# A change to a kernel

A Trainium2 kernel in raw Bass. Each change is traced through the code before it is run; then its result is given, and at the end why.

## The inputs

From the reference program:

~~~python
kernel_name = 'mk_macaron_d1_jaxref_r8_b0f5b7'
~~~

The reference program's inputs, by name, type and shape:

~~~text
L0_attn_x: float32 [16, 256, 128]
L0_attn_W_attn: float32 [128, 384]
L0_attn_b_attn: float32 [384]
L0_attn_W_proj: float32 [128, 128]
L0_attn_b_proj: float32 [128]
L0_ffn_Wg: float32 [16, 128]
L0_ffn_bg: float32 [16]
L0_ffn_Wgu: float32 [16, 128, 256]
L0_ffn_bgu: float32 [16, 256]
L0_ffn_Wd: float32 [16, 128, 128]
L0_ffn_bd: float32 [16, 128]
~~~

## The kernel

This version passes the check below. Parts that the changes do not touch are left out, as marked.

~~~python
from contextlib import ExitStack
import numpy as np
import concourse.bass as bass
from concourse import mybir
F32 = mybir.dt.float32
F32R = mybir.dt.float32r
BF16 = mybir.dt.bfloat16
I32 = mybir.dt.int32
U32 = mybir.dt.uint32
ALU = mybir.AluOpType
ACT = mybir.ActivationFunctionType
AX = mybir.AxisListType
P = 128
B, T, C = 16, 256, 128
N = B * T
NT = N // P
QUAD = 4
# ... lines 18 to 20 left out
E, TOPK, F = 16, 2, 128
ROW = C + 1
REGION = N + P
TILES = N * TOPK // P + E
UNROLL = 8
DUOS = UNROLL // 2
TURNS = TILES // UNROLL
ALPHA, LIMIT, EPS = 1.702, 7.0, 1e-5
ROUND = 1.5 * 2.0 ** 23
EW = 2 * F + C
# ... lines 31 to 33 left out
GRP = 4
QT = T // P
HALF = P // 2
PARTS = HALF // D
ROWS_V = HALF + D
SLOTS = 4
UNITS = SLOTS * GRP
TURNS_A = B // SLOTS
K_ID, K_TRI = 0, 128
# ... lines 43 to 50 left out
def shape_constants():
# ... lines 52 to 56 left out
    k[:, K_EW:K_EW + E] = np.arange(E) * EW
# ... lines 58 to 72 left out
class Chain:
    def __init__(self, eng, sem):
        self.eng, self.sem, self.count, self.turns = eng, sem, 0, 0
    def mark(self, ins):
        ins.then_inc(self.sem, 1)
        self.count += 1
        return self.count + self.turns
    def wait(self, value=None):
        self.eng.wait_ge(self.sem, self.count + self.turns if value is None else value)
    def begin(self, turn, per_turn):
        self.start, self.per_turn = self.count, per_turn
        self.turns = turn * per_turn
    def end(self, turns):
        assert self.count - self.start == self.per_turn, (self.count - self.start, self.per_turn)
        self.count = self.start + turns * self.per_turn
        self.turns = 0
def build_block(nc, x, w_g, b_g, w_gu, w_d, b_gu, b_d, b_attn, b_proj, w_attn, w_proj, konst, out):
    ctx = ExitStack()
    with ctx:
        def sb(name, shape, dt=F32):
            return ctx.enter_context(nc.sbuf_tensor(name, shape, dt))
        def sem(name):
            return ctx.enter_context(nc.semaphore(name))
        banks = ctx.enter_context(nc.psum_tensor("banks", [P, 8, 512], F32))
        bank = [banks[:, i, :] for i in range(8)]
        rows_dram = nc.dram_tensor("rows_by_expert", (P + E * REGION, ROW), F32, kind="Internal").ap()
        stack_dram = [[nc.dram_tensor(f"{n}_by_part{i}", (P, PARTS, QUAD * P), BF16, kind="Internal").ap() for i in range(2)] for n in "qk"]
        results_dram = nc.dram_tensor("results_by_token", ((N * TOPK + TILES * P), C), F32, kind="Internal").ap()
        xs = sb("x_resident", [P, QT + NT, C])
        xr = xs[:, QT:, :]
        kc = sb("konst_sb", [P, K_W])
        ident = kc[:, K_ID:K_ID + P]
        tri = sb("tri", [P, P], BF16)
        ones = sb("ones", [P, P], BF16)
        utri = sb("utri", [E, 2 * E], BF16)
        wg = sb("wg", [P, E])
        bg = sb("bg", [P, E])
        w_all = sb("w_experts", [P, E * EW])
        zeros = sb("zeros", [P, ROW])
        NB = E + 1
        bias_in = sb("bias_in", [NB, EW])
# ... lines 114 to 120 stand in the diff
        mv = sb("mv", [P, NT, 2])
        veps = sb("veps", [P, NT])
        rstd = sb("rstd", [P, NT])
        neghalf = sb("neghalf", [P, NT])
        xnT = sb("xnT", [P, 2, QUAD * P])
# ... lines 126 to 149 left out
        tabc = sb("tabc", [P, 2], I32)
        zrow = sb("zrow", [E, 1], I32)
        tab = sb("tab", [1, 2 * TILES + E], I32)
        xt = sb("xt", [P, UNROLL, ROW])
        goes_to = sb("goes_to", [P, UNROLL], I32)
# ... lines 155 to 161 stand in the diff
        w_out = sb("w_proj_sb", [P, C])
        bqk = sb("bqk", [P, 2])
        identb = sb("identb", [P, P], BF16)
        mask_q = sb("mask_q", [P, P], BF16)
        mask_k = sb("mask_k", [P, P], BF16)
# ... lines 167 to 173 left out
        parts = [sb(f"{n}_parts", [P, 3, QUAD * P], BF16) for n in "qk"]
        rest = [buf.rearrange("p a n f -> p (a n f)") for buf in (sig, upc)]
        stack = [sb(f"{n}_stack", [P, SLOTS // 2, H // 2, QUAD * P], BF16) for n in "qk"]
        mraw = sb("mraw", [P, QT, GRP])
        mrest = sb("mrest", [P, QT, GRP])
# ... lines 179 to 191 stand in the diff
            return f == 1 and q < MERGED
        def rows_of(f, q):
            return row_bufs[q % BUFS] if merged(f, q) else rows[:, QUAD * q:QUAD * q + QUAD, :, :]
        def xnT_of(f, q):
            return xT.rearrange("p a c -> p (a c)") if merged(f, q) else xnT[:, q % 2, :]
# ... lines 197 to 203 left out
        def read_until(s):
            return sum(2 * q + first <= s for q in range(MERGED) for first in (3, 5))
        last_results = vz.rearrange("p a w -> p (a w)")[:, 0:NT * TOPK * C].rearrange("p (n c) -> p n c", n=NT)
# ... lines 207 to 210 left out
        s_setup = sem("s_setup")
# ... lines 212 to 228 left out
        s_tab = sem("s_tab")
# ... lines 230 to 232 left out
        s_wts = sem("s_wts")
        s_xt = [sem(f"s_xt{i}") for i in range(UNROLL)]
        s_xTp = sem("s_xTp")
        s_goes = sem("s_goes")
        s_xT = sem("s_xT")
# ... lines 238 to 245 stand in the diff
        s_got = [sem(f"s_got{i}") for i in range(NQ)]
        s_comb = sem("s_comb")
        s_out = sem("s_out")
        s_watt = sem("s_watt")
        s_asetup = sem("s_asetup")
# ... lines 251 to 285 left out
        PAIRS = TILES // 2
        block = ctx.enter_context(nc.Block())
        def stack_all(sp):
            def stack_pair(turn, half):
                x = turn * 2 + half
                first = isinstance(x, int)
                scored = None if first else sp.snap(x * 8 - 8)
                for which in range(2):
                    sp.wait_ge(a_low[which], x + 1)
                    if which == 0 and not first:
                        sp.wait_ge(a_st, scored)
                    src, dst = parts[which], stack_dram[which][half]
                    if which == 0:
# ... lines 299 to 305 left out
                for which in range(2):
                    sp.wait_ge(a_spread[which], x * 48 + 48)
                    sp.dma_start(stack[which][:, half, :, :], stack_dram[which][half].rearrange("(m r) p t -> (r p) m t", m=H // 2)).then_inc(a_stack[half], 16)
            for half in range(2):
                stack_pair(0, half)
            with sp.Fori(1, TURNS_A) as t:
                for half in range(2):
                    stack_pair(t, half)
        def zero_tiles(eng, half):
            with eng.Fori(0, E // 8) as e:
                for r in registers(nc, eng, tab[0:1, bass.ds(e * 4 + (2 * TILES + half * E // 2), 4)], E * REGION):
                    eng.dma_start(rows_dram[bass.ds(r, P), :], zeros[:, :]).then_inc(s_zero, 16)
        @block.sync
        def _(sp):
# ... lines 320 to 325 left out
            sp.dma_start(bias_in[0:E, 0:2 * F], b_gu).then_inc(s_bias3, 16)
            sp.dma_start(bias_in[0:E, 2 * F:EW], b_d).then_inc(s_bias3, 16)
            sp.dma_start(bias_in[E:NB, 0:C], b_attn[2:3, :]).then_inc(s_bias3, 16)
            sp.dma_start(bias_in[E:NB, C:2 * C], b_proj).then_inc(s_bias3, 16)
            sp.dma_start(bias_in[E:NB, 2 * C:EW], b_proj).then_inc(s_bias3, 16)
# ... lines 331 to 337 stand in the diff
            sp.dma_start(w_out[:, :], w_proj).then_inc(s_watt, 16)
            for i in range(2):
                sp.dma_start(bqk[:, i:i + 1], b_attn[i:i + 1, :].rearrange("a c -> c a")).then_inc(s_watt, 16)
            for f in range(2):
                if f == 1:
                    stack_all(sp)
                sp.wait_ge(s_ends, f + 1)
                sp.dma_start(tab[0:1, 2 * TILES:2 * TILES + E], zrow[:, :]).then_inc(s_tab_ends, 16)
# ... lines 346 to 352 left out
                for k in range(2):
                    sp.dma_start(tab[0:1, k * TILES:(k + 1) * TILES], tabc[0:TILES, k:k + 1]).then_inc(s_tab, 16)
                sp.wait_ge(s_tab, 32 * (f + 1))
# ... lines 356 to 360 left out
                def rows_of_tiles(turn, u):
                    return registers(nc, sp, tab[0:1, bass.ds(turn * UNROLL + (TILES + u), 4)], E * REGION)
                def load_tile(r, u):
                    sp.dma_start(xt[:, u, :], rows_dram[bass.ds(r, P), :]).then_inc(s_xt[u], 16)
                for u in range(0, UNROLL, 4):
                    for i, r in enumerate(rows_of_tiles(0, u)):
                        load_tile(r, u + i)
                with sp.Fori(1, TURNS) as t:
                    for k in range(DUOS):
                        sp.wait_ge(s_goes, t * DUOS + (k + 1 - DUOS) + f * PAIRS)
# ... lines 371 to 374 left out
            for k in range(DUOS):
                sp.wait_ge(s_store[k], 32 * TURNS * 2)
            for q in range(1, NQ, 2):
                sp.dma_start(last_results[:, q * QUAD:(q + 1) * QUAD, :], results_t[:, q * QUAD:(q + 1) * QUAD, :]).then_inc(s_got[q], 16)
            for q in range(NQ):
                sp.wait_ge(s_comb, q + 1)
                sp.dma_start(out_t[:, QUAD * q:QUAD * q + QUAD, :], xr[:, QUAD * q:QUAD * q + QUAD, :]).then_inc(s_out, 16)
            sp.wait_ge(s_out, 16 * NQ)
        @block.gpsimd
# ... lines 384 to 389 stand in the diff
                    def load_results(x):
                        pool.dma_start(a_yg.rearrange("p (n k) c -> p n (k c)", n=QUAD), results_t[:, bass.ds(x * QUAD, QUAD), :]).then_inc(a_got, 16)
                    def root_of_pair(x):
                        pool.wait_ge(a_veps, x)
                        nc.gpsimd.tensor_tensor(a_rs[:, :], a_ve[:, :], neghalf[:, 0:QUAD], ALU.pow).then_inc(a_rstd, 1)
                    def parts_of_pair(x):
                        for which in range(2):
                            pool.wait_ge(s_pool, 2)
                            pool.wait_ge(a_rest[which], x)
                            nc.gpsimd.tensor_copy(parts[which][:, 1, :], rest[which][:, :]).then_inc(a_mid, 1)
                            pool.wait_ge(a_mid, x * 2 + (which - 3))
                            nc.gpsimd.tensor_tensor(parts[which][:, 2, :], rest[which][:, :], parts[which][:, 1, :],
                                                    ALU.subtract).then_inc(a_low[which], 1)
# ... lines 403 to 406 left out
                    with pool.Fori(2, B // 2) as x:
# ... lines 408 to 417 left out
                def scatter(q):
                    pool.wait_ge(s_pos, f * NQ + q + 1)
                    pool.wait_ge(s_copy, f * NQ + q + 1)
                    for i in range(QUAD):
                        for k in range(TOPK):
                            c = (QUAD * q + i) * TOPK + k
                            pool.indirect_dma_start(
                                out=rows_dram, out_offset=bass.IndirectOffsetOnAxis(ap=posi[:, c:c + 1], axis=0),
# ... lines 426 to 445 left out
                with pool.Fori(f * TURNS + 1, (f + 1) * TURNS + 1) as t:
                    for k in range(DUOS):
                        pool.wait_ge(s_pool, 2)
                        pool.wait_ge(s_ysb[k], t)
                        for i in range(2):
                            pool.indirect_dma_start(
                                out=results_dram, out_offset=bass.IndirectOffsetOnAxis(ap=goes_to[:, 2 * k + i:2 * k + i + 1], axis=0),
                                in_=ysb[:, k, i, :], in_offset=None).then_inc(s_store[k], 16)
                for k in range(DUOS):
                    pool.wait_ge(s_store[k], 32 * TURNS * (f + 1))
        def attention_scalar(act, router):
            def evac_xT(x):
                act.wait_ge(a_Tp, x + 1)
                nc.scalar.activation(xaT[:, :], bank[7][:, :], ACT.Identity).then_inc(a_xT, 1)
            def high(which, x):
                act.wait_ge(a_made[which], x + 1)
                beyond_first(act, a_spread[which], x * 48)
                nc.scalar.activation(parts[which][:, 0, :], bank[7][:, :], ACT.Identity, bias=bqk[:, which:which + 1]).then_inc(a_high[which], 1)
            def evac_v(x, half):
                act.wait_ge(a_v, x + 1)
                to = vz[:, half * 2 * QT * GRP:(half + 1) * 2 * QT * GRP, :].rearrange("p a (j w) -> p a j w", j=GRP)
                nc.scalar.activation(to[:, :, :, 0:D], bank[7][:, :].rearrange("p (a j d) -> p a j d", j=GRP, d=D), ACT.Identity).then_inc(a_vs, 1)
            def evac_max(t, s):
                n = t * UNITS + s
                act.wait_ge(a_mTp, n + 1)
                beyond_first(act, a_st, n - 1)
                nc.scalar.activation(mT[:, s % 2, :], bank[7][0:3 * GRP, 0:QT * P], ACT.Identity, scale=-1.0).then_inc(a_mT, 1)
            def exp(t, s):
                n = t * UNITS + s
                act.wait_ge(a_st, n + 1)
                nc.scalar.activation(pT[:, s % 2, :],
                                     banks[:, 3:6, :].rearrange("p a q -> p (a q)"), ACT.Exp, scale=SCALE).then_inc(a_exp, 1)
            def evac_sums(b):
                act.wait_ge(a_pv, (b + 1) * GRP)
                act.wait_ge(a_y, b * 2 + 2)
                nc.scalar.activation(ysum[:, :], bank[6][:, :], ACT.Identity).then_inc(a_ysum, 1)
# ... lines 482 to 508 left out
        def _(act):
            for f in range(2):
                def copy_rows(q):
                    act.wait_ge(s_xn, f * NQ + q + 1)
                    nc.scalar.activation(rows_of(f, q)[:, :, 1, 0:C], rows_of(f, q)[:, :, 0, 0:C], ACT.Identity).then_inc(s_copy, 1)
                def evac_xn(q):
# ... lines 515 to 519 left out
                    nc.scalar.activation(xnT_of(f, q), bank[7] if merged(f, q) else bank[q % 2], ACT.Identity).then_inc(s_xnT, 1)
                def router(t, s):
                    if isinstance(t, int) and t == TURNS_A - 1:
# ... lines 523 to 530 left out
                    evac_xn(q)
                act.wait_ge(s_mask, (f + 1) * NQ)
                nc.scalar.activation(wts[:, 0, :], gap[:, :], ACT.Sigmoid).then_inc(s_wts, 1)
                nc.scalar.activation(wts[:, 1, :], gap[:, :], ACT.Sigmoid, scale=-1.0).then_inc(s_wts, 1)
                act.wait_ge(s_tab_ends, 16 * (f + 1))
                if f == 0:
# ... lines 537 to 562 stand in the diff
                act.dma_start(last_results[:, q * QUAD:(q + 1) * QUAD, :], results_t[:, q * QUAD:(q + 1) * QUAD, :]).then_inc(s_got[q], 16)
        def attention_vector(dve, ch, router):
            def row(x, i):
                return xr[:, bass.ds(x * QUAD + i, 1), :].rearrange("p a c -> p (a c)")
            def combine(x):
                dve.wait_ge(a_got, (x + 1) * 16)
                for k in range(TOPK):
                    for i in range(QUAD):
                        last = nc.vector.scalar_tensor_tensor(out=row(x, i), in0=a_yg[:, TOPK * i + k, :], scalar=wts[:, k, bass.ds(x * QUAD + i, 1)],
                                                              in1=row(x, i), op0=ALU.mult, op1=ALU.add)
                        if k < TOPK - 1:
                            ch.mark(last)
                    if k < TOPK - 1:
                        ch.wait()
                last.then_inc(a_comb, 1)
            def settle():
                ch.wait()
                ch.mark(nc.vector.memset(spare[:, :], 0.0))
            def stats(x):
# ... lines 582 to 588 left out
                ch.wait()
                nc.vector.tensor_scalar(a_ve[:, :], a_mv[:, :, 1], EPS, None, ALU.add).then_inc(a_veps, 1)
            def normalise(x):
                dve.wait_ge(a_rstd, x + 1)
                beyond_first(dve, a_Tp, x)
                for i in range(QUAD):
                    last = nc.vector.tensor_scalar(xa[:, i, :], row(x, i), a_mv[:, i, 0:1], a_rs[:, i:i + 1], ALU.subtract, ALU.mult)
                last.then_inc(a_xn, 1)
            def split_rest(which, x):
                dve.wait_ge(a_high[which], x + 1)
                beyond_first(dve, a_low[which], x)
                nc.vector.scalar_tensor_tensor(out=rest[which][:, :], in0=bank[7][:, :], scalar=bqk[:, which:which + 1],
                                               in1=parts[which][:, 0, :], op0=ALU.add, op1=ALU.subtract).then_inc(a_rest[which], 1)
            def row_max(t, s):
                n = t * UNITS + s
                dve.wait_ge(a_s, n + 1)
                beyond_first(dve, a_mTp, n)
                ch.mark(nc.vector.tensor_reduce(mraw[:, 0, :], bank[0][:, :].rearrange("p (g k) -> p g k", g=GRP), AX.X, ALU.max))
                ch.mark(nc.vector.tensor_reduce(mraw[:, 1, :], banks[:, 1:3, :].rearrange("p a (g k) -> p (a g) k", g=2), AX.X, ALU.max))
                ch.wait()
                ch.mark(nc.vector.tensor_copy(mparts[:, :, 0, :], mraw[:, :, :]))
                ch.wait()
                ch.mark(nc.vector.tensor_tensor(mrest[:, :, :], mraw[:, :, :], mparts[:, :, 0, :], ALU.subtract))
                ch.wait()
                ch.mark(nc.vector.tensor_copy(mparts[:, :, 1, :], mrest[:, :, :]))
                ch.wait()
                nc.vector.tensor_tensor(mparts[:, :, 2, :], mrest[:, :, :], mparts[:, :, 1, :], ALU.subtract).then_inc(a_max, 1)
            def divide(b, half):
# ... lines 617 to 620 left out
                ch.wait()
                for i in range(2):
                    g, r = 2 * half + i, i * HALF
                    last = nc.vector.tensor_tensor(yT[g * 32:(g + 1) * 32, :], ysum[r:r + 32, c], rsum[r + 32:r + 64, c], ALU.mult)
                last.then_inc(a_y, 1)
            def add_attention(b):
                dve.wait_ge(a_proj, b + 2)
                rows = xs[:, bass.ds((b + 1) * QT, QT), :].rearrange("p n c -> p (n c)")
                nc.vector.tensor_tensor(rows, bank[7][:, 0:QT * C], rows, ALU.add).then_inc(a_x2, 1)
            for x in range(2):
# ... lines 631 to 633 left out
                if x == 0:
                    for which in range(2):
                        split_rest(which, 0)
                        dve.wait_ge(a_rest[which], 1)
                        ch.mark(nc.vector.tensor_copy(parts[which][:, 1, :], rest[which][:, :]))
                        ch.wait()
                        nc.vector.tensor_tensor(parts[which][:, 2, :], rest[which][:, :], parts[which][:, 1, :],
                                                ALU.subtract).then_inc(a_low[which], 1)
            row_max(0, 0)
            row_max(0, 1)
            def unit(t, s):
# ... lines 645 to 655 left out
                if steps.add is not None:
                    add_attention(steps.add)
# ... lines 658 to 666 left out
            add_attention(B - 1)
        @block.vector
        def _(dve):
            ch = Chain(dve, s_vec)
            def setup():
# ... lines 672 to 677 stand in the diff
                nc.vector.tensor_copy(mask_q[:, :], kc[:, K_MQ:K_MQ + P]).then_inc(s_asetup, 1)
                nc.vector.tensor_copy(mask_k[:, :], kc[:, K_MK:K_MK + P]).then_inc(s_asetup, 1)
                nc.vector.memset(zeros[:, C:ROW], float(2 * (N * TOPK + TILES * P))).then_inc(s_number, 1)
                nc.vector.memset(ysum[:, :], 1.0).then_inc(a_ysum, 1)
                nc.vector.memset(xs[:, 0:QT, :], 0.0).then_inc(s_asetup, 1)
                nc.vector.tensor_copy(select[:, :, :].rearrange("p a k -> p (a k)"), kc[0:3 * GRP, K_SEL:K_SEL + GRP * P]).then_inc(s_asetup, 1)
            for f in range(2):
                def stats(q):
# ... lines 686 to 691 left out
                    ch.wait()
                    for t in range(QUAD * q, QUAD * q + QUAD):
                        ch.mark(nc.vector.bn_aggr(mv[:, t, :], st6[:, t, :]))
                def variances(q0, q1):
                    ch.wait()
                    ts = slice(QUAD * q0, QUAD * q1)
                    nc.vector.tensor_scalar(veps[:, ts], mv[:, ts, 1], EPS, None, ALU.add).then_inc(s_veps, 1)
                def normalise(q):
                    if merged(f, q) and q >= BUFS:
                        dve.wait_ge(s_buf[q % BUFS], 16 * QUAD * TOPK * (q // BUFS))
                    nc.vector.tensor_copy(rows_of(f, q)[:, :, :, C], kc[:, K_NUM + q * QUAD * TOPK:K_NUM + (q + 1) * QUAD * TOPK].rearrange(
                        "p (n k) -> p n k", k=TOPK)).then_inc(s_number, 1)
                    dve.wait_ge(s_rstd, q // 2 + 3 if f == 1 else 1 if q < EARLY else 2)
                    for t in range(QUAD * q, QUAD * q + QUAD):
                        last = nc.vector.tensor_scalar(rows_of(f, q)[:, t - QUAD * q, 0, 0:C], xr[:, t, :], mv[:, t, 0:1], rstd[:, t:t + 1],
                                                       ALU.subtract, ALU.mult)
                    last.then_inc(s_xn, 1)
# ... lines 709 to 715 left out
                def after_read(q, what):
                    if merged(f, q):
                        dve.wait_ge(s_read, reads[what, q])
                    else:
                        ch.wait()
                def read_logits(q):
                    dve.wait_ge(s_logit, f * NQ + q + 1)
                    read(q, "logits", nc.vector.tensor_tensor(lg[:, q, :, :], logits_bank(f, q).rearrange("p (n e) -> p n e", n=QUAD),
                                                              bg[:, :].unsqueeze(1).to_broadcast([P, QUAD, E]), ALU.add))
                def top2(q):
# ... lines 726 to 729 left out
                    ch.wait()
# ... lines 731 to 733 left out
                    ch.wait()
                    ch.mark(nc.vector.tensor_copy(mif[:, ts, :], mi[:, ts, 0:TOPK]))
                    ch.wait()
# ... lines 737 to 740 left out
                    ch.wait()
                    ch.mark(nc.vector.tensor_tensor(mask[:, ts, :], oh[:, ts, 0, :], oh[:, ts, 1, :], ALU.add))
                    ch.wait()
                    ch.mark(nc.vector.tensor_reduce(msum[:, q, :], mask[:, ts, :].rearrange("p n e -> p e n"), AX.X, ALU.add))
                    ch.wait()
                    nc.vector.tensor_tensor(macc[:, q + 1, :], macc[:, q, :], msum[:, q, :], ALU.add).then_inc(s_mask, 1)
                def read_ranks(q):
                    dve.wait_ge(s_rank, f * NQ + q + 1)
                    read(q, "ranks", nc.vector.tensor_tensor(rank[:, q, :, :], ranks_bank(f, q).rearrange("p (n e) -> p n e", n=QUAD),
                                                             kc[:, K_BASE:K_BASE + E].unsqueeze(1).to_broadcast([P, QUAD, E]), ALU.add))
                def positions(q):
                    after_read(q, "ranks")
                    for k in range(TOPK):
                        ch.mark(nc.vector.tensor_tensor(
                            rsel[:, q, :, :].rearrange("p (n k) e -> p n k e", k=TOPK)[:, :, k, :],
                            oh[:, QUAD * q:QUAD * q + QUAD, k, :], rank[:, q, :, :], ALU.mult))
                    ch.wait()
                    cs = slice(QUAD * TOPK * q, QUAD * TOPK * (q + 1))
                    ch.mark(nc.vector.tensor_reduce(posf[:, cs], rsel[:, q, :, :], AX.X, ALU.add))
                    ch.wait()
                    nc.vector.tensor_copy(posi[:, cs], posf[:, cs]).then_inc(s_pos, 1)
                def split_biases():
                    dve.wait_ge(s_bias3, 80)
                    ch.mark(nc.vector.tensor_copy(bias_hi[:, :], bias_in[:, :]))
                    ch.wait()
                    ch.mark(nc.vector.tensor_tensor(bias_in[:, :], bias_in[:, :], bias_hi[:, :], ALU.subtract))
                    ch.wait()
                    ch.mark(nc.vector.tensor_copy(bias_mid[:, :], bias_in[:, :]))
                    ch.wait()
                    ch.mark(nc.vector.tensor_tensor(bias_in[:, :], bias_in[:, :], bias_mid[:, :], ALU.subtract))
                    ch.wait()
                    nc.vector.tensor_copy(bias_lo[:, :], bias_in[:, :]).then_inc(s_setup, 1)
                def router(t, s, before):
                    if not isinstance(t, int) or t < TURNS_A - 1:
# ... lines 775 to 829 left out
                nc.vector.tensor_scalar(zrow[:, :], bank[6][0:E, 0:1], kc[0:E, K_BASEP:K_BASEP + 1], None, ALU.add).then_inc(s_ends, 1)
                ch.mark(nc.vector.tensor_scalar(cnt[:, :], bank[6][0:E, 0:P], 1.0 / P, (P - 1.0) / P - 0.5 + 0.5 / P, ALU.mult, ALU.add))
                ch.wait()
                ch.mark(nc.vector.tensor_scalar(cntr[:, :], cnt[:, :], ROUND, None, ALU.add))
                ch.wait()
                nc.vector.tensor_scalar(ntile[:, :], cntr[:, :], -ROUND, None, ALU.add).then_inc(s_ntile, 1)
                dve.wait_ge(s_cum, f + 1)
                ch.mark(nc.vector.tensor_copy(cum[:, :], bank[7][:, 0:2 * E]))
                ch.wait()
                ch.mark(nc.vector.scalar_tensor_tensor(out=delta[:, :], in0=cum[:, E:2 * E], scalar=float(P),
                                                       in1=kc[:, K_BASE:K_BASE + E], op0=ALU.mult, op1=ALU.subtract))
                ch.mark(nc.vector.tensor_scalar(below[:, :], cum[:, :], kc[:, K_ROW:K_ROW + 1], None, ALU.is_le))
                ch.wait()
                ch.mark(nc.vector.tensor_tensor(hot[:, :], below[:, E:2 * E], below[:, 0:E], ALU.subtract))
                ch.mark(nc.vector.tensor_scalar(rowof[:, :], delta[:, :], -1.0, kc[:, K_ROW128:K_ROW128 + 1], ALU.mult, ALU.add))
                ch.wait()
                ch.mark(nc.vector.tensor_tensor(tmp2[:, 0, :], hot[:, :], kc[:, K_EW:K_EW + E], ALU.mult))
                ch.mark(nc.vector.tensor_tensor(tmp2[:, 1, :], hot[:, :], rowof[:, :], ALU.mult))
                ch.wait()
# ... lines 849 to 854 stand in the diff
                def gate(t, k):
                    n = t * DUOS + k + f * PAIRS
                    beyond_first(dve, s_store[k], (t + f * TURNS) * 32)
# ... lines 858 to 879 stand in the diff
                    dve.wait_ge(s_got[q], 16)
                    for k in range(TOPK):
                        for t in range(q * QUAD, (q + 1) * QUAD):
                            ins = nc.vector.scalar_tensor_tensor(out=xr[:, t, :], in0=last_results[:, t, k * C:(k + 1) * C],
                                                                 scalar=wts[:, k, t:t + 1], in1=xr[:, t, :], op0=ALU.mult, op1=ALU.add)
                            if k < TOPK - 1:
                                ch.mark(ins)
                        if k < TOPK - 1:
                            ch.wait()
                    ins.then_inc(s_comb, 1)
        def attention_tensor(pe, router):
            pe.wait_ge(s_watt, 64)
            pe.wait_ge(s_asetup, 5)
            def rows_T(x):
                pe.wait_ge(a_xn, x + 1)
                for i in range(QUAD):
                    last = nc.tensor.transpose(bank[7][:, i * P:(i + 1) * P], xa[:, i, :], ident)
                last.then_inc(a_Tp, 1)
            def project(which, x):
                if which == 0:
                    pe.wait_ge(a_xT, x + 1)
                nc.tensor.matmul(bank[7][:, :], w_in[:, which * C:(which + 1) * C], xaT[:, :], start=True, stop=True).then_inc(a_made[which], 1)
# ... lines 902 to 908 stand in the diff
                v, j = s // GRP, s % GRP
                r = j % 2 * HALF
                return slice(r, r + HALF), v // 2, 2 * g + j // 2, v % 2 * T
            def scores(t, s):
                n, v, j = t * UNITS + s, s // GRP, s % GRP
                if j == 0 and v % 2 == 0:
                    pe.wait_ge(a_stack[v // 2], (t + 1) * 32)
                beyond_first(pe, a_max, n)
# ... lines 917 to 926 left out
                for g in range(GRP):
                    r, pair, m, o = head(t, s, g)
                    for kt in range(QT):
                        c = g % 2 * T + kt * P
                        last = nc.tensor.matmul(bank[1 + g // 2][:, c:c + P], q[r, pair, m, o + P:o + T], k[r, pair, m, o + kt * P:o + (kt + 1) * P],
                                                start=False, stop=g % 2 == 1 and kt == 1)
                last.then_inc(a_s, 1)
            def max_T(t, s):
                n = t * UNITS + s
                pe.wait_ge(a_max, n + 1)
                for qt in range(QT):
                    last = nc.tensor.matmul(bank[7][0:3 * GRP, qt * P:(qt + 1) * P], mparts[:, qt, :, :].rearrange("p a g -> p (a g)"),
                                            identb[:, :], start=True, stop=True)
                last.then_inc(a_mTp, 1)
            def weights(t, s):
                n = t * UNITS + s
                pe.wait_ge(a_mT, n + 1)
                beyond_first(pe, a_exp, n)
# ... lines 945 to 957 left out
                for g in range(GRP):
                    r, pair, m, o = head(t, s, g)
                    last = nc.tensor.matmul(bank[5][:, g * P:(g + 1) * P], k[r, pair, m, o + P:o + T], q[r, pair, m, o + P:o + T],
                                            start=False, stop=g == GRP - 1)
                last.then_inc(a_st, 1)
            def weigh_values(t, s):
# ... lines 964 to 969 left out
                for g in range(GRP):
                    r, c = g % 2 * HALF, g // 2 * T
                    for kt in range(QT):
                        of_head = vz[:, (v * QT + kt) * GRP + g, j * HALF:(j + 1) * HALF]
                        w = pT[:, s % 2, g * T:(g + 1) * T] if kt == 0 else pT[:, s % 2, GRP * T + g * P:GRP * T + (g + 1) * P]
                        last = nc.tensor.matmul(bank[6][r:r + HALF, c + kt * P:c + T], of_head, w,
                                                start=j == 0 and g < 2 and kt == 0, stop=j == GRP - 1 and g >= 2 and kt == 1)
                last.then_inc(a_pv, 1)
            def project_out(b):
# ... lines 979 to 985 stand in the diff
            project(0, 0)
            pe.wait_ge(a_rest[0], 1)
            project(1, 0)
            pe.wait_ge(a_rest[1], 1)
            values(0)
# ... lines 991 to 1003 left out
            def last_turn(t):
                return isinstance(t, int) and t == TURNS_A - 1
# ... lines 1006 to 1012 left out
            def unit(t, s):
# ... lines 1014 to 1042 left out
                if last_turn(t) and any(router_step(s, first) is not None for first in (2, 3, 5)):
# ... lines 1044 to 1050 left out
        def _(pe):
            pe.wait_ge(s_const, 48)
            for f in range(2):
                def transposes(q):
# ... lines 1055 to 1058 left out
                    for i in range(QUAD):
                        last = nc.tensor.transpose(to[:, i * P:(i + 1) * P], rows_of(f, q)[:, i, 0, 0:C], ident)
                    last.then_inc(s_xnTp, 1)
                def logits(q):
                    pe.wait_ge(s_xnT, f * NQ + q + 1)
                    if q >= 2:
                        pe.wait_ge(s_mask, f * NQ + q - 1)
                    for i in range(QUAD):
                        last = nc.tensor.matmul(logits_bank(f, q)[:, i * E:(i + 1) * E], xnT_of(f, q)[:, i * P:(i + 1) * P], wg[:, :],
                                                start=True, stop=True)
# ... lines 1069 to 1075 stand in the diff
                    o = ranks_bank(f, q)
                    nc.tensor.matmul(o, tri[:, :], mask[:, QUAD * q:QUAD * q + QUAD, :].rearrange("p n e -> p (n e)"), start=True, stop=False)
                    for i in range(QUAD - 1):
                        n = QUAD - 1 - i
                        nc.tensor.matmul(o[:, (i + 1) * E:].rearrange("p (n e) -> p n e", n=n), ones[:, :],
                                         mask[:, QUAD * q + i, :].unsqueeze(1).to_broadcast([P, n, E]), start=False, stop=False)
                    nc.tensor.matmul(o.rearrange("p (n e) -> p n e", n=QUAD), ones[:, :],
# ... lines 1083 to 1093 left out
                    if q < NQ:
                        transposes(q)
                        logits(q)
                    if q > f * MERGED:
                        ranks(q - 1)
# ... lines 1099 to 1108 stand in the diff
                    if key not in held:
# ... lines 1110 to 1149 stand in the diff
        b = t * SLOTS + v
        last = isinstance(t, int) and t == TURNS_A - 1
        half = v // 2
        self.half = 1 - half
        def pair(ahead):
            x = t * 2 + half + ahead
            return x if not isinstance(x, int) or x < B // 2 else None
        self.scores_next = not last or s + 2 < UNITS
        self.max_next = not last or s + 1 < UNITS
        self.q = self.k = self.v = self.x = self.sums = self.project = None
        self.divide = self.add = self.combine = self.normalise = None
# ... lines 1161 to 1172 left out
        if j == 0 and (not isinstance(b, int) or b > 0):
# ... lines 1174 to 1176 left out
        if j == 3:
            self.project = self.add = b - 1
def after(t, s, ahead):
    return t + (s + ahead) // UNITS, (s + ahead) % UNITS
def attention_loop(eng, unit, chain):
    unit(0, 0)
    with eng.Fori(0, TURNS_A - 1) as t:
        if chain:
            chain[0].begin(t, chain[1])
        for s in range(1, UNITS + 1):
            unit(t, s)
    if chain:
        chain[0].end(TURNS_A - 1)
    for s in range(1, UNITS):
        unit(TURNS_A - 1, s)
ATT_CHAIN = 116
def registers(nc, eng, table, most):
    return nc.values_load_multi_w_load_instructions(table, engines=[eng.engine], min_val=0, max_val=most,
                                                    skip_runtime_bounds_check_because="the table is made on the chip")[1]
# ... lines 1196 to 1203 stand in the diff
            turn, k2 = t + pair // DUOS, pair % DUOS
            if isinstance(turn, int) and not from_turn <= turn < to_turn:
                continue
            step(turn, k2)
    def turn(t):
        for k in range(DUOS):
            slot(t, k, 0, TURNS)
# ... lines 1211 to 1218 stand in the diff
    import concourse.bacc as bacc
    from concourse.bass_utils import run_bass_kernel_spmd
    w = {k: np.asarray(v) for k, v in inputs.items()}
    parts = {
        "x": w["L0_attn_x"].reshape(N, C),
        "w_g": w["L0_ffn_Wg"].T,
        "b_g": w["L0_ffn_bg"],
        "w_gu": w["L0_ffn_Wgu"].reshape(E, C, F, 2).transpose(1, 0, 3, 2).reshape(C, E * 2 * F),
        "w_d": w["L0_ffn_Wd"].transpose(1, 0, 2).reshape(F, E * C),
        "b_gu": w["L0_ffn_bgu"].reshape(E, F, 2).transpose(0, 2, 1).reshape(E, 2 * F),
        "b_d": w["L0_ffn_bd"],
        "b_attn": w["L0_attn_b_attn"].reshape(3, C),
        "b_proj": w["L0_attn_b_proj"].reshape(1, C),
# ... lines 1232 to 1240 left out
    out = nc.dram_tensor("out", (N, C), F32, kind="ExternalOutput").ap()
# ... lines 1242 to 1244 left out
~~~

## The check

Each version is built for the chip and then run in the instruction-level simulator with its race detector on. The run must end, and the outputs must be finite and agree with the reference within bounds. A version can fail by a data race, a semaphore race, a deadlock, NaN or inf, wrong values, a read of memory that it has not written, or a refusal by the build. The simulator fills memory that was never written with NaN and refuses most reads of bytes that still belong to an earlier tile.

## Change 1, to the kernel above

~~~diff
--- before.py
+++ after.py
@@ -114,7 +114,7 @@
         bias_hi = sb("bias_hi", [NB, EW], BF16)
         bias_mid = sb("bias_mid", [NB, EW], BF16)
         bias_lo = sb("bias_lo", [NB, EW], BF16)
-        bias3 = sb("bias3", [3, NB * EW], BF16)
+        bias3 = sb("bias3", [P, NB * EW], BF16)
         vz = sb("values_spread", [P, SLOTS * QT * GRP, GRP * ROWS_V])
         rows = vz.rearrange("p a w -> p (a w)")[:, 0:NT * TOPK * ROW].rearrange("p (n k c) -> p n k c", n=NT, k=TOPK)
         st6 = sb("st6", [P, NT, 6])
@@ -155,7 +155,10 @@
         xT = sb("xT", [P, 2, 2 * P])
         sig = sb("sig", [P, 2, 2, F])
         upc = sb("upc", [P, 2, 2, F])
-        gT = sb("gT", [P, 2, 2 * P])
+        spare_rows = sb("row_buf", [P, QUAD * TOPK * ROW])
+        gT = spare_rows[:, 0:DUOS * 2 * P].rearrange("p (k f) -> p k f", k=DUOS)
+        spread = sb("spread", [P, P])
+        share = sb("share", [P, P], BF16)
         ysb_rows = sb("ysb", [P, QUAD * TOPK * ROW])
         ysb = ysb_rows[:, 0:UNROLL * C].rearrange("p (k i c) -> p k i c", k=DUOS, i=2)
         w_in = sb("w_attn_sb", [P, 3 * C])
@@ -179,13 +182,14 @@
         mparts = sb("mparts", [P, QT, 3, GRP], BF16)
         mT = sb("mT", [3 * GRP, 2, QT * P], BF16)
         pT = sb("pT", [P, 2, 3 * GRP * P])
+        w_tile = pT.rearrange("p a w -> p (a w)").rearrange("p (u w) -> p u w", u=UNROLL)
         ysum = sb("ysum", [P, QT * 2 * P])
         rsum = sb("rsum", [P, QT * 2 * P])
         yT = sb("yT", [P, QT * P])
         spare = sb("spare", [P, 1])
         yg_rows = sb("yg", [P, QUAD * TOPK, ROW])
         a_yg = yg_rows.rearrange("p n c -> p (n c)")[:, 0:QUAD * TOPK * C].rearrange("p (n c) -> p n c", c=C)
-        row_bufs = [buf.rearrange("p (n k) c -> p n k c", k=TOPK) for buf in (xt, yg_rows, sb("row_buf", [P, QUAD * TOPK, ROW]))]
+        row_bufs = [buf.rearrange("p (n k) c -> p n k c", k=TOPK) for buf in (xt, yg_rows, spare_rows.rearrange("p (n c) -> p n c", c=ROW))]
         row_bufs.append(ysb_rows.rearrange("p (n k c) -> p n k c", n=QUAD, k=TOPK))
         BUFS = len(row_bufs)
         def merged(f, q):
@@ -238,8 +242,10 @@
         s_gu = sem("s_gu")
         s_sig = sem("s_sig")
         s_gated = sem("s_gated")
-        s_gTp = sem("s_gTp")
-        s_gT = sem("s_gT")
+        s_bzero = sem("s_bzero")
+        s_fix = sem("s_fix")
+        s_fixed = sem("s_fixed")
+        s_w = sem("s_w")
         s_y = sem("s_y")
         s_ysb = [sem(f"s_ysb{k}") for k in range(DUOS)]
         s_store = [sem(f"s_store{k}") for k in range(DUOS)]
@@ -331,7 +337,8 @@
             w_of_expert = w_all.rearrange("p (e w) -> p e w", e=E)
             sp.dma_start(w_of_expert[:, :, 0:2 * F], w_gu.rearrange("p (e w) -> p e w", e=E)).then_inc(s_wexp, 16)
             sp.dma_start(w_of_expert[:, :, 2 * F:EW], w_d.rearrange("p (e w) -> p e w", e=E)).then_inc(s_wexp, 16)
-            sp.wait_ge(s_setup, 2)
+            sp.wait_ge(s_bzero, 1)
+            sp.wait_ge(s_setup, 4)
             for r, part in enumerate((bias_hi, bias_mid, bias_lo)):
                 sp.dma_start(bias3[r:r + 1, :].rearrange("a (e w) -> a e w", e=NB), part[:, :]).then_inc(s_bias3, 16)
             sp.dma_start(w_in[:, :], w_attn).then_inc(s_watt, 16)
@@ -384,6 +391,7 @@
         def _(pool):
             nc.gpsimd.memset(zeros[:, 0:C], 0.0).then_inc(s_pool, 1)
             nc.gpsimd.memset(neghalf[:, :], -0.5).then_inc(s_pool, 1)
+            nc.gpsimd.memset(bias3[:, :], 0.0).then_inc(s_bzero, 1)
             pool.wait_ge(s_pool, 2)
             for f in range(2):
                 if f == 1:
@@ -537,26 +545,29 @@
                     act.wait_ge(s_pool, 1)
                     act.wait_ge(s_number, 1)
                 zero_tiles(act, 1)
+                act.wait_ge(s_tab, 32 * (f + 1))
+                if f == 0:
+                    act.wait_ge(s_fixed, E // 2)
+                experts = {}
+                def copy_weights(t, k):
+                    n = t * DUOS + k + f * PAIRS
+                    key = (t if isinstance(t, int) else str(t), k // 2)
+                    if key not in experts:
+                        experts[key] = registers(nc, act, tab[0:1, bass.ds(t * UNROLL + k // 2 * 4, 4)], (E - 1) * EW)
+                    beyond_first(act, s_y, n - (DUOS - 1))
+                    for i in range(2):
+                        last = nc.scalar.activation(w_tile[:, 2 * k + i, :], w_all[:, bass.ds(experts[key][k % 2 * 2 + i], EW)], ACT.Identity)
+                    last.then_inc(s_w, 1)
                 def evac_x(t, k):
                     n = t * DUOS + k + f * PAIRS
                     act.wait_ge(s_xTp, n + 1)
-                    nc.scalar.activation(xT[:, k % 2, :], bank[k % 2][:, 0:2 * P], ACT.Identity).then_inc(s_xT, 1)
+                    nc.scalar.activation(xT[:, k % 2, :], bank[k % 2][:, 0:2 * P], ACT.Identity, bias=1.0).then_inc(s_xT, 1)
                 def sigmoid(t, k):
                     n = t * DUOS + k + f * PAIRS
                     act.wait_ge(s_gu, n + 1)
-                    nc.scalar.activation(sig[:, k % 2, :, :], bank[2 + k % 2][:, :].rearrange("p (n w) -> p n w", n=2)[:, :, 0:F],
+                    nc.scalar.activation(sig[:, k % 2, :, :].rearrange("p n f -> p (n f)"), bank[2 + k % 2][:, 0:2 * P],
                                          ACT.Sigmoid, scale=ALPHA).then_inc(s_sig, 1)
-                def evac_g(t, k):
-                    n = t * DUOS + k + f * PAIRS
-                    act.wait_ge(s_gTp, n + 1)
-                    nc.scalar.activation(gT[:, k % 2, :], bank[4 + k % 2][:, 0:2 * P], ACT.Identity).then_inc(s_gT, 1)
-                def evac_y(t, k):
-                    n = t * DUOS + k + f * PAIRS
-                    act.wait_ge(s_y, n + 1)
-                    beyond_first(act, s_store[k], (t + f * TURNS) * 32)
-                    nc.scalar.activation(ysb[:, k, :, :].rearrange("p n c -> p (n c)"), bank[6 + k % 2][:, 0:2 * P],
-                                         ACT.Identity).then_inc(s_ysb[k], 1)
-                expert_pipeline(act, evac_x, sigmoid, evac_g, evac_y)
+                expert_pipeline(act, (1, evac_x), (2, sigmoid), (0, copy_weights))
             for k in range(DUOS):
                 act.wait_ge(s_store[k], 32 * TURNS * 2)
             for q in range(0, NQ, 2):
@@ -672,6 +683,8 @@
                 dve.wait_ge(s_const, 48)
                 nc.vector.tensor_copy(tri[:, :], kc[:, K_TRI:K_TRI + P]).then_inc(s_setup, 1)
                 ch.mark(nc.vector.memset(ones[:, :], 1.0))
+                nc.vector.memset(spread[:, :], -1.0 / C).then_inc(s_setup, 1)
+                nc.vector.memset(share[:, :], 1.0 / C).then_inc(s_setup, 1)
                 ch.mark(nc.vector.tensor_copy(utri[:, :], kc[0:E, K_U:K_U + 2 * E]))
                 ch.mark(nc.vector.memset(macc[:, :, :], 0.0))
                 nc.vector.tensor_copy(identb[:, :], ident).then_inc(s_asetup, 1)
@@ -849,6 +862,12 @@
                 ch.mark(nc.vector.tensor_reduce(tabf[:, :], tmp2[:, :, :], AX.X, ALU.add))
                 ch.wait()
                 nc.vector.tensor_copy(tabc[:, :], tabf[:, :]).then_inc(s_table, 1)
+                if f == 0:
+                    w_of = w_all.rearrange("p (e w) -> p e w", e=E)
+                    for n in range(E // 2):
+                        dve.wait_ge(s_fix, n + 1)
+                        nc.vector.tensor_tensor(w_of[:, 2 * n:2 * n + 2, 0:2 * F], bank[n % 4].rearrange("p (n w) -> p n w", n=2),
+                                                w_of[:, 2 * n:2 * n + 2, 0:2 * F], ALU.add).then_inc(s_fixed, 1)
                 dve.wait_ge(s_wts, 2 * (f + 1))
                 ch.mark(nc.vector.tensor_scalar(wts[:, :, :], wts[:, :, :], 0.5, None, ALU.mult))
                 ch.wait()
@@ -858,22 +877,18 @@
                     dve.wait_ge(s_sig, n + 1)
                     nc.vector.tensor_tensor(goes_to[:, 2 * k:2 * k + 2], xt[:, 2 * k:2 * k + 2, C],
                                             kc[:, bass.ds(t * UNROLL + (K_NONE + 2 * k), 2)], ALU.min).then_inc(s_goes, 1)
-                    gu = bank[2 + k % 2][:, :].rearrange("p (n w) -> p n w", n=2)
-                    ch.mark(nc.vector.scalar_tensor_tensor(out=sig[:, k % 2, :, :], in0=gu[:, :, 0:F], scalar=LIMIT,
-                                                           in1=sig[:, k % 2, :, :], op0=ALU.min, op1=ALU.mult))
-                    ch.mark(nc.vector.tensor_scalar(upc[:, k % 2, :, :], gu[:, :, F:2 * F], LIMIT, -LIMIT, ALU.min, ALU.max))
-                    ch.wait()
-                    nc.vector.scalar_tensor_tensor(out=upc[:, k % 2, :, :], in0=upc[:, k % 2, :, :], scalar=1.0,
-                                                   in1=sig[:, k % 2, :, :], op0=ALU.add, op1=ALU.mult).then_inc(s_gated, 1)
-                ch.begin(0, 2 * DUOS)
-                for k in range(DUOS):
-                    gate(0, k)
-                ch.end(1)
-                with dve.Fori(1, TURNS) as t:
-                    ch.begin(t - 1, 2 * DUOS)
-                    for k in range(DUOS):
-                        gate(t, k)
-                ch.end(TURNS - 1)
+                    gu = bank[2 + k % 2]
+                    gated, ups = (buf[:, k % 2, :, :].rearrange("p n f -> p (n f)") for buf in (sig, upc))
+                    ch.mark(nc.vector.scalar_tensor_tensor(out=gated, in0=gu[:, 0:2 * P], scalar=LIMIT, in1=gated, op0=ALU.min, op1=ALU.mult))
+                    ch.mark(nc.vector.tensor_scalar(ups, gu[:, 2 * P:4 * P], LIMIT, -LIMIT, ALU.min, ALU.max))
+                    ch.wait()
+                    nc.vector.scalar_tensor_tensor(out=gT[:, k, :], in0=ups, scalar=1.0, in1=gated, op0=ALU.add, op1=ALU.mult).then_inc(s_gated, 1)
+                def evac_y(t, k):
+                    n = t * DUOS + k + f * PAIRS
+                    dve.wait_ge(s_y, n + 1)
+                    beyond_first(dve, s_store[k], (t + f * TURNS) * 32)
+                    nc.vector.tensor_copy(ysb[:, k, :, :].rearrange("p n c -> p (n c)"), bank[6 + k % 2][:, 0:2 * P]).then_inc(s_ysb[k], 1)
+                expert_pipeline(dve, (2, gate), (4, evac_y), chain=(ch, 2))
                 if f == 0:
                     continue
                 for q in range(NQ):
@@ -902,7 +917,7 @@
             def values(x):
                 for i in range(QUAD):
                     o = bank[7][:, i * C:(i + 1) * C]
-                    nc.tensor.matmul(o, ones[0:3, :], bias3[:, E * EW:E * EW + C], start=True, stop=False)
+                    nc.tensor.matmul(o, ones[0:3, :], bias3[0:3, E * EW:E * EW + C], start=True, stop=False)
                     last = nc.tensor.matmul(o, xaT[:, i * P:(i + 1) * P], w_in[:, 2 * C:3 * C], start=False, stop=True)
                 last.then_inc(a_v, 1)
             def head(t, s, g):
@@ -979,7 +994,7 @@
                 pe.wait_ge(a_y, b * 2 + 4)
                 for i in range(QT):
                     o = bank[7][:, i * C:(i + 1) * C]
-                    nc.tensor.matmul(o, ones[0:3, :], bias3[:, E * EW + C:E * EW + 2 * C], start=True, stop=False)
+                    nc.tensor.matmul(o, ones[0:3, :], bias3[0:3, E * EW + C:E * EW + 2 * C], start=True, stop=False)
                     last = nc.tensor.matmul(o, yT[:, i * P:(i + 1) * P], w_out[:, :], start=False, stop=True)
                 last.then_inc(a_proj, 1)
             rows_T(0)
@@ -1069,7 +1084,7 @@
                     last.then_inc(s_logit, 1)
                 def ranks(q):
                     if q == 0 and f == 0:
-                        pe.wait_ge(s_setup, 1)
+                        pe.wait_ge(s_setup, 3)
                     pe.wait_ge(s_mask, f * NQ + q + 1)
                     if q >= 2:
                         pe.wait_ge(s_pos, f * NQ + q - 1)
@@ -1099,10 +1114,19 @@
                 nc.tensor.matmul(bank[6][0:E, 0:P], macc[:, NQ, :], ones[:, :], start=True, stop=True).then_inc(s_count, 1)
                 pe.wait_ge(s_ntile, f + 1)
                 nc.tensor.matmul(bank[7][:, 0:2 * E], ntile[:, :], utri[:, :], start=True, stop=True).then_inc(s_cum, 1)
-                pe.wait_ge(s_tab, 32 * (f + 1))
                 if f == 0:
                     pe.wait_ge(s_wexp, 32)
                     pe.wait_ge(s_bias3, 80 + 48)
+                    for n in range(E // 2):
+                        if n >= 4:
+                            pe.wait_ge(s_fixed, n - 3)
+                        for i in range(2):
+                            o, at = bank[n % 4][:, i * 2 * F:(i + 1) * 2 * F], (2 * n + i) * EW
+                            nc.tensor.matmul(o, share[0:3, :], bias3[0:3, at:at + 2 * F], start=True, stop=False)
+                            last = nc.tensor.matmul(o, spread[:, :], w_all[:, at:at + 2 * F], start=False, stop=True)
+                        last.then_inc(s_fix, 1)
+                    pe.wait_ge(s_fixed, E // 2)
+                pe.wait_ge(s_tab, 32 * (f + 1))
                 held = {}
                 def offsets(t, k):
                     key = (t if isinstance(t, int) else str(t), k // 2)
@@ -1110,40 +1134,39 @@
                         held[key] = registers(nc, pe, tab[0:1, bass.ds(t * UNROLL + k // 2 * 4, 4)], (E - 1) * EW)
                     return held[key][k % 2 * 2:k % 2 * 2 + 2]
                 def turn_x(t, k):
-                    n = t * DUOS + k + f * PAIRS
                     for i in range(2):
                         pe.wait_ge(s_xt[2 * k + i], (t + 1 + f * TURNS) * 16)
                     for i in range(2):
                         last = nc.tensor.transpose(bank[k % 2][:, i * P:(i + 1) * P], xt[:, 2 * k + i, 0:C], ident)
                     last.then_inc(s_xTp, 1)
+                def down_bias(t, k):
+                    e = offsets(t, k)
+                    beyond_first(pe, s_ysb[(k + 2) % DUOS], t + (k // 2 + f * TURNS))
+                    for i in range(2):
+                        nc.tensor.matmul(bank[6 + k % 2][:, i * C:(i + 1) * C], ones[:, :], bias3[:, bass.ds(e[i] + 2 * F, C)], start=i == 0, stop=False)
                 def gate_up(t, k):
                     n = t * DUOS + k + f * PAIRS
-                    e = offsets(t, k)
+                    pe.wait_ge(s_w, n + 1)
                     pe.wait_ge(s_xT, n + 1)
+                    beyond_first(pe, s_gated, n - 1)
                     for i in range(2):
-                        o = bank[2 + k % 2][:, i * 2 * F:(i + 1) * 2 * F]
-                        nc.tensor.matmul(o, ones[0:3, :], bias3[:, bass.ds(e[i], 2 * F)], start=True, stop=False)
-                        last = nc.tensor.matmul(o, xT[:, k % 2, i * P:(i + 1) * P], w_all[:, bass.ds(e[i], 2 * F)],
-                                                start=False, stop=True)
+                        for which in range(2):
+                            for h in range(2):
+                                at = which * 2 * P + i * P
+                                last = nc.tensor.matmul(bank[2 + k % 2][h * HALF:(h + 1) * HALF, at:at + P],
+                                                        w_tile[:, 2 * k + i, which * F + h * HALF:which * F + (h + 1) * HALF],
+                                                        xT[:, k % 2, i * P:(i + 1) * P], start=True, stop=True)
                     last.then_inc(s_gu, 1)
-                def turn_g(t, k):
+                def down(t, k):
                     n = t * DUOS + k + f * PAIRS
                     pe.wait_ge(s_gated, n + 1)
                     for i in range(2):
-                        last = nc.tensor.transpose(bank[4 + k % 2][:, i * P:(i + 1) * P], upc[:, k % 2, i, :], ident)
-                    last.then_inc(s_gTp, 1)
-                def down(t, k):
-                    n = t * DUOS + k + f * PAIRS
-                    e = offsets(t, k)
-                    pe.wait_ge(s_gT, n + 1)
-                    beyond_first(pe, s_ysb[(k + 2) % DUOS], t + (k // 2 + f * TURNS))
-                    for i in range(2):
-                        o = bank[6 + k % 2][:, i * C:(i + 1) * C]
-                        nc.tensor.matmul(o, ones[0:3, :], bias3[:, bass.ds(e[i] + 2 * F, C)], start=True, stop=False)
-                        last = nc.tensor.matmul(o, gT[:, k % 2, i * P:(i + 1) * P], w_all[:, bass.ds(e[i] + 2 * F, C)],
-                                                start=False, stop=True)
+                        for h in range(2):
+                            last = nc.tensor.matmul(bank[6 + k % 2][h * HALF:(h + 1) * HALF, i * C:(i + 1) * C],
+                                                    gT[:, k, i * P + h * HALF:i * P + (h + 1) * HALF],
+                                                    w_tile[:, 2 * k + i, 2 * F:EW], start=False, stop=i == 1)
                     last.then_inc(s_y, 1)
-                expert_pipeline(pe, turn_x, gate_up, turn_g, down)
+                expert_pipeline(pe, (1, turn_x), (4, down_bias), (2, gate_up), (4, down))
 class Steps:
     def __init__(self, t, s):
         v, j = s // GRP, s % GRP
@@ -1196,8 +1219,7 @@
 def beyond_first(eng, sem, value):
     if not isinstance(value, int) or value > 0:
         eng.wait_ge(sem, value)
-def expert_pipeline(eng, first, second, third, fourth):
-    steps = ((0, first), (1, second), (3, fourth), (2, third))
+def expert_pipeline(eng, *steps, chain=None):
     def slot(t, k, from_turn, to_turn):
         for behind, step in steps:
             pair = k - behind
@@ -1211,8 +1233,12 @@
     turn(0)
     turn(1)
     with eng.Fori(2, TURNS) as t:
+        if chain:
+            chain[0].begin(t - 2, chain[1] * DUOS)
         turn(t)
-    for k in range(len(steps) - 1):
+    if chain:
+        chain[0].end(TURNS - 2)
+    for k in range(max(behind for behind, _ in steps)):
         slot(TURNS, k, 0, TURNS)
 _OUT = (B, T, C)
 def kernel(**inputs):
~~~

### Trace

1. Hunks in order.
 - `bias3` grows from 3 to P partitions.
 - `gT` becomes a view of `spare_rows` (`row_buf`), one slot per duo. `spread` (F32) and `share` (BF16) are new.
 - `w_tile` is a view of `pT`, and `row_bufs[2]` now comes from `spare_rows`.
 - Semaphores: `s_gTp` and `s_gT` go; `s_bzero`, `s_fix`, `s_fixed`, `s_w` come.
 - sync waits `s_bzero` 1 and `s_setup` 4; gpsimd zeroes `bias3`.
 - ScalarE gains `copy_weights` and `bias=1.0`, and loses `evac_g` and `evac_y`.
 - VectorE gains two memsets, the weight fix on banks 0-3, a flat `gate` and `evac_y`.
 - TensorE: `bias3[0:3]` slices, `s_setup` 3, the fix matmuls, `down_bias`, a transposed `gate_up` and a split `down`.
 - `expert_pipeline` takes steps and a chain.

2. Sizes. E=16, EW=384, TILES=80, TURNS=10, PAIRS=40. `pT` holds 2*3*4*128 = 3072 floats = 8*384, so `w_tile` is [P,8,384]. `spare_rows` has 8*129 = 1032 floats and `gT` takes 1024. SBUF reserves bytes on all partitions anyway, so `bias3` adds nothing; 512+256 bytes come and the old 2048-byte `gT` goes. Space shrinks.

3. Is the arithmetic the same? The fix makes W' = W + (b - S)/C, where S is the column sum: `spread` gives -S/C and `share[0:3]` times three bias rows gives b/C. Then (x+1)·W' = xW + S + (sum x + C)(b-S)/C. Rows are normalised, so sum x is about 0 and the result is xW + b. Padding rows are zero in `zeros[:, 0:C]`, also sum 0. 1/128 is exact in bf16. The values hold up to rounding.

4. Setup counts. `s_setup` goes tri 1, spread 2, share 3, `bias_lo` 4, all from VectorE. `ranks(0)` waits 3, covering both new constants before TensorE uses them; sync waits 4, covering the last bias part. Could the part DMAs race the zeroing? `sp.wait_ge(s_bzero, 1)` precedes them, and TensorE waits `80 + 48`, so rows 3..127 are zero and rows 0..2 loaded before `down_bias` reads all 128.

5. Could `split_biases` come after the new `s_fix` wait and hang? Sync must pass `s_setup` 4 before it reaches the `s_tab` DMAs, and VectorE's gates depend on those. No call stands in the printed run from `tabc` to `gate`, so it comes earlier. The call itself is left out.

6. Fix loop. n=0..3 use banks 0..3; n=4 waits `s_fixed` 1, n=7 waits 4. Each is the VectorE read of the bank's earlier content. The second `start=True` in a bank clears bits only after the first expert's group is complete, and data stays. VectorE writes experts 2n, 2n+1 after `s_fix` n+1, when both matmuls that read them are done. One PSUM input, one SBUF input: legal. ScalarE waits `s_fixed` 8 and TensorE too. The fix now runs before `s_tab`; the last logits reads must precede it. Their order is in lines left out; the chain wait before `ntile` covers any marked read ahead of it.

7. Pipeline schedule at slot j. TensorE: turn_x(j-1), down_bias(j-4), gate_up(j-2), down(j-4). ScalarE: evac_x(j-1), sigmoid(j-2), copy(j). VectorE: gate(j-2), evac_y(j-4). copy(j) waits `s_y` >= j-3, down of pair j-4, whose inputs were gated in VectorE slot j-2. gate_up(j-2) needs the copy from ScalarE slot j-2 and evac_x from slot j-1. No cycle. j=0: every other step has turn -1 and is skipped. Tail: max behind is 1 or more on every engine; ScalarE runs 2 slots, the others 4, and `copy_weights` gets turn 10 and is skipped.

8. Reuse of `w_tile`. Pair n takes slots 2k and 2k+1, last read by down(n-4), and `n - (DUOS - 1)` = n-3 is exactly its count. n=3 gives 0, skipped rightly; n=4 gives 1. Against attention: `exp` writes `pT` after `a_st`, a later TensorE matmul, and matmuls complete in order per the Trainium skill's page "TensorE: Matmul & The Clock Gate". On the way back, ScalarE's wait for `s_tab` 64 follows `s_count` of f=1, after attention.

9. Banks 2/3 and `sig`. gate_up(n) waits `s_gated` n-1, the gate of pair n-2 with the same parity; n=2 waits 1. sigmoid(n) follows via `s_gu`, so `sig` and `upc` are free. `xT[k%2]`: evac_x(n) waits turn_x(n) in slot n+1, behind gate_up(n-2) of slot n. Bank k%2: turn_x(n) follows that gate_up, which waited `s_xT` n-1.

10. `gT`: gate(n) at VectorE slot n+2 follows evac_y(n-4) at slot n, which waited for down(n-4). For f=1 `gT` overlays `row_bufs[2]`, whose scatter DMA must have read it. The tile loads need the scattered rows in DRAM first, and the gate follows the loads through `s_xt`, `s_xTp`, `s_xT`, `s_gu` and `s_sig`. The wait on the scatters is in lines left out, though `xt` itself is a row buffer with the same need.

11. PSUM bits in `down`. `down_bias` i=0 starts and clears the bank; i=1 with start off finds clear bits and overwrites, as the Trainium skill's PSUM page gives for groups on disjoint columns. Only gate_up in another bank stands before `down`, which adds in 64-partition halves. Bank reuse: pair (t,2) waits `s_ysb[0]` >= t+1 and (t,0) waits `s_ysb[2]` >= t, both pair n-2. Outputs start at 0 or 64, which are legal.

12. Layout. Gates at columns i*128, ups at 256+i*128, features on partitions. `gate` reads 0:256 and 256:512, writes `gT` [F, tokens], and `down` takes 64 token columns as stationary. Correct orientation.

13. Chain. Fori 2..9 holds four gates of 2 marks = 8 = `chain[1] * DUOS`; `begin(t - 2, 8)` and `end(8)` agree with eight trips. Turns 0, 1 and the tail count plainly.

14. Register keys: TensorE uses only turn t-1 in the loop, ScalarE only t; each key is loaded before use in the same body. The offset bound 15*384 plus 384 is the width of `w_all`. VectorE's last `evac_y` before attention is ordered to TensorE through `a_xn`.

15. Weighing: no printed line fails. The riskiest access is `w_tile` over `pT`, closed by `beyond_first(act, s_y, n - (DUOS - 1))` and the `s_tab` wait. Residual doubt is the early use of banks 0-3 in the fix, the constant bias of 1.0, and the scatter wait in lines left out. The forecast is a pass.

Verdict before the run: it passes the check (chance of passing: 82 in 100).

### Result

The version passed the check. It also gave the right result on a Trainium2 chip.

## Why change 1 passed

A near version failed with a data race:

~~~text
PsumBankConflict: PSUM bank conflict (core 0): PE WRITE(banks) and the earlier DVE READ(banks) both use PSUM bank 0, partitions 0-31, and nothing orders them: the earlier instruction is DVE instruction #302 and engine PE is only synchronized with DVE instructions through #301.
Prior Instruction I-2682 : DVE TensorTensor wait:S[s_fix]>=5 out=[dt.float32@w_experts_set+3072:[[6144, 128], [384, 2], [1, 256]]] in=[dt.float32@banks_set:[[4096, 128], [1, 512]], dt.float32@w_experts_set+3072:[[6144, 128], [384, 2], [1, 256]]] op=AluOpType.add  update:S[s_fixed]++1
[cut]
~~~

From that version to this one:

~~~diff
--- before.py
+++ after.py
@@ -1126,4 +1126,5 @@
                             last = nc.tensor.matmul(o, spread[:, :], w_all[:, at:at + 2 * F], start=False, stop=True)
                         last.then_inc(s_fix, 1)
+                    pe.wait_ge(s_fixed, E // 2)
                 pe.wait_ge(s_tab, 32 * (f + 1))
                 held = {}
~~~

The weak place is the hand-over of banks 0 to 3 from the one-time weight fix to the expert pipeline. VectorE reads `bank[n % 4]` for n = 0 to 7 and raises `s_fixed` each time. Inside its loop TensorE waits only `pe.wait_ge(s_fixed, n - 3)`, which reaches 4 at n = 7. The reads for n = 4 to 7, one in each of the four banks, are therefore not yet ordered with TensorE when the loop ends.

`turn_x` then transposes into `bank[k % 2]` and waits only for `s_xt`. ScalarE's `act.wait_ge(s_fixed, E // 2)` does not hold TensorE back there.

The message shows this: the earlier read waits `s_fix` >= 5, so it is n = 4 in bank 0, and TensorE is synchronized only through #301, the read for n = 3. The message does not name the write; it is likely the first transpose of `turn_x(0, 0)`.

The only line that differs, `pe.wait_ge(s_fixed, E // 2)`, waits for 8 and so orders all eight reads before any pipeline write. The rule, that two engines may not access one bank and quadrant unordered, comes from the message and from the Trainium skill's PSUM page.

The trace in hindsight. The forecast was right. Step 6 decided it: it counted n = 7 waiting for 4 and noted that TensorE also waits for `s_fixed` 8. It used that wait for the weights; it did not ask who next writes banks 0 to 3, and step 9 left out `turn_x` after the fix. Step 15 ranked `w_tile` as riskiest and kept the banks only as a doubt. Steps 5, 6 and 10 rested partly on left-out lines: the place of `split_biases`, the last logits reads and the scatter wait. The pass settles in the simulator that these and the `bias=1.0` weight fix hold; the right result on the chip supports the arithmetic there.

To carry over. When a one-time loop rotates through PSUM banks with a lagging wait, check that the writing engine also waits for the final reads before later code writes those banks. A full wait on another engine helps only if the next writer depends on it.
